# Rework of the sync-engine DMA queue: clearing of the DRAM slot table, and the order of the maxima, key and expert-weight transfers inside the unit loop

A Trainium2 kernel in raw Bass, reviewed for correctness before it was run.

## The reference

~~~python
import numpy as np
import jax
import jax.numpy as jnp
def _softmax(x, axis=-1):
    return jax.nn.softmax(x, axis=axis)
def _gelu(x):
    return jax.nn.gelu(x, approximate=True)
def _silu(x):
    return jax.nn.silu(x)
def _sigmoid(x):
    return jax.nn.sigmoid(x)
def _layernorm(x, axis=-1, eps=1e-05):
    m = jnp.mean(x, axis=axis, keepdims=True)
    v = jnp.var(x, axis=axis, keepdims=True)
    return (x - m) / jnp.sqrt(v + eps)
def _scatter_add(tgt, idx, src, axis=0):
    return tgt.at[idx].add(src)
def _segment_sum(src, seg, n):
    return jax.ops.segment_sum(src, seg, n)
kernel_name = 'mk_recurrent_d1_jaxref_r8_e9e358'
def setup_inputs(seed: int=0):
    np.random.seed(seed)
    _w = jnp.asarray
    def _L0_attn_setup():
        import jax, jax.numpy as jnp
        import numpy as np
        D_MODEL = 128
        NUM_HEADS = 16
        HEAD_DIM = D_MODEL // NUM_HEADS
        WINDOW = 128
        SCALE = HEAD_DIM ** (-0.5)
        key = jax.random.key(seed)
        ks = jax.random.split(key, 5)
        B, S = (2, 256)
        x = jax.random.normal(ks[0], (B, S, D_MODEL), dtype=jnp.float32)
        init = lambda k: jax.random.normal(k, (D_MODEL, D_MODEL), dtype=jnp.float32) * D_MODEL ** (-0.5)
        return {'x': x, 'Wq': init(ks[1]), 'Wk': init(ks[2]), 'Wv': init(ks[3]), 'Wo': init(ks[4])}
    _L0_attn_in = _L0_attn_setup()
    def _L0_ffn_setup():
        import jax, jax.numpy as jnp
        import numpy as np
        E, D, F = (8, 128, 512)
        B, S = (4, 256)
        def _layernorm(x, g, b, eps=1e-05):
            mu = jnp.mean(x, axis=-1, keepdims=True)
            var = jnp.var(x, axis=-1, keepdims=True)
            return (x - mu) * jax.lax.rsqrt(var + eps) * g + b
        key = jax.random.key(seed)
        ks = jax.random.split(key, 5)
        return {'input_features': jax.random.normal(ks[0], (B, S, D), jnp.float32), 'centroids': jax.random.normal(ks[1], (E, D), jnp.float32) * 0.1, 'ln_g': jnp.ones((E, D), jnp.float32), 'ln_b': jnp.zeros((E, D), jnp.float32), 'w1': jax.random.normal(ks[2], (E, F, D), jnp.float32) * (1.0 / np.sqrt(D).astype(np.float32)), 'b1': jnp.zeros((E, F), jnp.float32), 'w2': jax.random.normal(ks[3], (E, D, F), jnp.float32) * (1.0 / np.sqrt(F).astype(np.float32)), 'b2': jnp.zeros((E, D), jnp.float32)}
    _L0_ffn_in = _L0_ffn_setup()
    _d = {'L0_attn_x': _L0_attn_in['x'], 'L0_attn_Wq': _L0_attn_in['Wq'], 'L0_attn_Wk': _L0_attn_in['Wk'], 'L0_attn_Wv': _L0_attn_in['Wv'], 'L0_attn_Wo': _L0_attn_in['Wo'], 'L0_ffn_centroids': _L0_ffn_in['centroids'], 'L0_ffn_ln_g': _L0_ffn_in['ln_g'], 'L0_ffn_ln_b': _L0_ffn_in['ln_b'], 'L0_ffn_w1': _L0_ffn_in['w1'], 'L0_ffn_b1': _L0_ffn_in['b1'], 'L0_ffn_w2': _L0_ffn_in['w2'], 'L0_ffn_b2': _L0_ffn_in['b2']}
    _x0 = _d['L0_attn_x']
    _d['L0_attn_x'] = jax.random.normal(jax.random.fold_in(jax.random.key(seed), 1), (4, 512, 128), dtype=_x0.dtype)
    del _x0
    return _d
def reference(L0_attn_x, L0_attn_Wq, L0_attn_Wk, L0_attn_Wv, L0_attn_Wo, L0_ffn_centroids, L0_ffn_ln_g, L0_ffn_ln_b, L0_ffn_w1, L0_ffn_b1, L0_ffn_w2, L0_ffn_b2):
    def _L0_attn_ref(x, Wq, Wk, Wv, Wo):
        import jax, jax.numpy as jnp
        import numpy as np
        D_MODEL = 128
        NUM_HEADS = 16
        HEAD_DIM = D_MODEL // NUM_HEADS
        WINDOW = 128
        SCALE = HEAD_DIM ** (-0.5)
        B, S, _ = x.shape
        def heads(W):
            return (x @ W.T).reshape(B, S, NUM_HEADS, HEAD_DIM).transpose(0, 2, 1, 3)
        q, k, v = (heads(Wq), heads(Wk), heads(Wv))
        attn = jnp.einsum('bhqd,bhkd->bhqk', q, k) * SCALE
        idx = jnp.arange(S)
        band = jnp.abs(idx[:, None] - idx[None, :]) <= WINDOW
        attn = jnp.where(band[None, None], attn, -jnp.inf)
        attn = jax.nn.softmax(attn, axis=-1)
        out = jnp.einsum('bhqk,bhkd->bhqd', attn, v)
        out = out.transpose(0, 2, 1, 3).reshape(B, S, D_MODEL)
        return out @ Wo.T
    def _L0_ffn_ref(input_features, centroids, ln_g, ln_b, w1, b1, w2, b2):
        import jax, jax.numpy as jnp
        import numpy as np
        E, D, F = (8, 128, 512)
        B, S = (4, 256)
        def _layernorm(x, g, b, eps=1e-05):
            mu = jnp.mean(x, axis=-1, keepdims=True)
            var = jnp.var(x, axis=-1, keepdims=True)
            return (x - mu) * jax.lax.rsqrt(var + eps) * g + b
        Bf, Sf, Df = input_features.shape
        x = input_features.reshape(-1, Df)
        aff = x @ centroids.T
        assign = jnp.argmax(aff, axis=1)
        order = jnp.argsort(assign)
        xs = x[order]
        es = assign[order]
        alpha = jax.nn.sigmoid(jnp.take_along_axis(aff[order], es[:, None], axis=1))
        nE = centroids.shape[0]
        y = jnp.zeros_like(xs)
        for e in range(nE):
            h = _layernorm(xs, ln_g[e], ln_b[e])
            h = jax.nn.relu(h @ w1[e].T + b1[e])
            ye = xs + h @ w2[e].T + b2[e]
            y = y + jnp.where((es == e)[:, None], ye, 0.0)
        out_sorted = alpha * y + (1.0 - alpha) * xs
        inv = jnp.argsort(order)
        return out_sorted[inv].reshape(Bf, Sf, Df)
    x = L0_attn_x
    xn = _layernorm(x, axis=-1)
    s = _L0_attn_ref(xn, L0_attn_Wq, L0_attn_Wk, L0_attn_Wv, L0_attn_Wo)
    g = _silu(_L0_ffn_ref(xn, L0_ffn_centroids, L0_ffn_ln_g, L0_ffn_ln_b, L0_ffn_w1, L0_ffn_b1, L0_ffn_w2, L0_ffn_b2))
    x = x + s * g
    return x
_drawn_inputs = setup_inputs
def setup_inputs(seed=0):
    import zlib
    import numpy as np
    out = dict(_drawn_inputs(seed))
    spreads = {'L0_ffn_ln_g': (1.0, 0.6),
     'L0_ffn_ln_b': (0.0, 0.8),
     'L0_ffn_b1': (0.0, 0.8),
     'L0_ffn_b2': (0.0, 0.8)}
    factors = {}
    for name, (base, spread) in spreads.items():
        noise = np.random.default_rng([zlib.crc32(name.encode()), seed]).standard_normal(out[name].shape)
        drawn = base * np.exp(spread * noise) if base else spread * noise
        out[name] = jnp.asarray(drawn.astype(out[name].dtype))
    for name, factor in factors.items():
        out[name] = (out[name] * factor).astype(out[name].dtype)
    return out
~~~

## The kernel before

This version passed the check below.

Parts that the change does not touch are left out, as marked.

~~~python
from contextlib import ExitStack
import concourse.bass as bass
from concourse import mybir
ALU = mybir.AluOpType
ACT = mybir.ActivationFunctionType
AX = mybir.AxisListType
F32 = mybir.dt.float32
F32R = mybir.dt.float32r
BF16 = mybir.dt.bfloat16
I32 = mybir.dt.int32
U32 = mybir.dt.uint32
P = 128
def build(nc, x, w_attn, small, w_ffn, b2, ident_in, out):
    T, D = x.shape
    B = 4
    S = T // B
    NT = T // P
    QT = S // P
    DH = 8
    H = D // DH
    G = H // 4
    SCALE = DH ** -0.5
    E = b2.shape[0]
    F = 512
    FC = F // P
    EPS = 1e-5
    NS = (T - E) // P + E
    NX = NS + 2
    ROW = D + 1
    UNITS = B * G
    STEPS = UNITS * QT
    LAG = 2
    QRING = 6
    RING = 3
    CLEARS = 4
    WARM = 14
    VW = DH + 1
    ITEMS = 2 * 2 + 2 * 4
    PER_STEP = 3
    AHEAD = 2 * ITEMS - PER_STEP
    CATCH_UP = 3
    MAX_STEPS = (UNITS * ITEMS - AHEAD) // PER_STEP
    FFN_AT = STEPS // 2
    PREFIX_AT = 3
    SEND_AT = PREFIX_AT + 5
    W1W, B1W, W2W = F, FC, FC * D
    O_B1, O_W2, O_B2 = W1W, W1W + B1W, W1W + B1W + W2W
    WW = O_B2 + D
    ST1 = W1W + B1W
    ST2 = W2W + D
    def q_tiles(kt):
        return max(0, kt - 1), min(QT, kt + 2)
    def item_of(n):
        u, i = divmod(n, ITEMS)
        if i < 2:
            return u, 0, (2 * i, 2 * i + 1)
        if i >= ITEMS - 2:
            i -= ITEMS - 2
            return u, QT - 1, (2 * i, 2 * i + 1)
        return u, 1 + (i - 2) // 4, ((i - 2) % 4,)
    def first_item(t):
        return AHEAD + PER_STEP * t - 2 * max(0, CATCH_UP - t)
    tasks = []
    for t in range(-1, STEPS + 8):
        u, kt = divmod(t, QT)
        g, b = u % G, u // G
        if t == -1:
            tasks += [(t, "affinity", 0), (t, "aff_turn", 0), (t, "max_t", 0)]
            continue
        if t == PREFIX_AT:
            tasks.append((t, "prefix", 0))
        if kt == 1 and u + 1 < UNITS:
            tasks.append((t, "max_t", u + 1))
        if kt == 0 and g == 0 and b + 1 < B:
            tasks.append((t, "q_proj", b + 1))
        if kt == 2 and g == 0 and b + 1 < B:
            tasks.append((t, "k_proj", b + 1))
        if kt == 3 and 1 <= u <= UNITS:
            tasks.append((t, "o_turn", u - 1))
        if kt == 0 and g == 1 and b >= 1:
            tasks.append((t, "on_turn", b - 1))
        if kt == 2 and g == 1 and b >= 1:
            tasks.append((t, "wo", b - 1))
    TURNS = (NS + 3) // 4
    assert TURNS == 6 and len({t for t, _, _ in tasks if t >= 0}) == len(tasks) - 3
    number = {(kind, arg): m for m, (_, kind, arg) in enumerate(tasks)}
    END = max(t for t, _, _ in tasks) + 1
    def emptied(kind, arg):
        return number[kind, arg] + 1
    def tasks_at(t):
        return [(kind, arg) for at, kind, arg in tasks if at == t]
    with ExitStack() as ctx:
        def sb(name, shape, dt=F32):
            return ctx.enter_context(nc.sbuf_tensor(name, shape, dt)).ap()
        def sem(name):
            return ctx.enter_context(nc.semaphore(name))
        ident = sb("ident", [P, P])
        before = sb("before", [P, P], BF16)
        ones_b = sb("ones_b", [P, P], BF16)
        xn = sb("xn", [P, NT, D])
        zrow = sb("zrow", [P, NT, ROW])
        xnT = sb("xnT", [P, T])
        wqk = sb("wqk", [P, 4, D])
        features = sb("features", [P, 4, E])
        cent32 = features.rearrange("p n e -> p (n e)")
        lng, lnb = features[:, 1, :], features[:, 2, :]
        wall = sb("wall", [P, E, WW])
        wall_flat = wall.rearrange("p e w -> p (e w)")
        vp = sb("vp", [P, NT * H * VW + 32 - VW])
        qhl = sb("qhl", [P, 2, S], F32R)
        khl = sb("khl", [P, 2, S], F32R)
        qst = sb("qst", [P, QRING, 4, S], F32R)
        kst = sb("kst", [P, 2, G, S], F32R)
        mneg = sb("mneg", [P, 2, 4 * QT])
        mT = sb("mT", [4 * QT, 2, P], F32R)
        probs = sb("probs", [P, RING, 4, 3 * P])
        oT = sb("oT", [P, 2, S])
        rden = sb("rden", [P, 2, QT, 4])
        on = sb("on", [P, QT, D])
        onT = sb("onT", [P, S])
        s0 = sb("s0", [P, QT, D])
        gtmp = sb("gtmp", [P, 2, QT * D])
        stats = sb("stats", [P, NT, 6])
        mv = sb("mv", [P, NT, 2])
        vare = sb("vare", [P, NT])
        rstd = sb("rstd", [P, NT])
        mv2 = sb("mv2", [P, NT, 2])
        rstd2 = sb("rstd2", [P, NT])
        shift2 = mv[:, :, 0]
        mhalf = sb("mhalf", [P, NT])
        pool_ws = sb("pool_ws", [P, 2 * ST1 + 2 * ST2 + 2 * F])
        zs = pool_ws[:, 0:NS * ROW].rearrange("p (j r) -> p j r", r=ROW)
        o = 0
        stage1, stage2, hid = [], [], []
        for par in range(2):
            stage1.append(pool_ws[:, o:o + ST1])
            o += ST1
        for par in range(2):
            stage2.append(pool_ws[:, o:o + ST2])
            o += ST2
        for par in range(2):
            hid.append(pool_ws[:, o:o + F])
            o += F
        zT = sb("zT", [P, NS * P])
        s_of = [s0] + [zT[:, S * (b - 1):S * b].rearrange("p (c d) -> p c d", d=D) for b in range(1, B)]
        dest = sb("dest", [P, NS], I32)
        dest1 = sb("dest1", [P, 2, 1], I32)
        ysb = sb("ysb", [P, 2, D])
# ... lines 149 to 167 left out
        expf = sb("expf", [P, NX])
        tile_gain = aff.rearrange("p c e -> p (c e)")[:, 0:NS]
        tile_bias = aff.rearrange("p c e -> p (c e)")[:, NS:2 * NS]
        expert = sb("expert", [1, NX], I32)
        ps = ctx.enter_context(nc.psum_tensor("ps", [P, 8, 512], F32))
        ST, SM, PV, MISC = 0, 3, 6, 7
        RINGS = SM - ST
        z_dram = nc.dram_tensor("z_dram", (NS * P, ROW), F32, kind="Internal").ap()
        f_dram = nc.dram_tensor("f_dram", (T + NS * P, D), F32, kind="Internal").ap()
# ... lines 177 to 217 left out
        experts_done = sem("experts_done")
        pre_made = sem("pre_made")
        z_cleared = sem("z_cleared")
        var2_done = sem("var2_done")
        rstd2_done = sem("rstd2_done")
        z_done = sem("z_done")
        z_sent = sem("z_sent")
        zs_in = sem("zs_in")
        dest_copied = sem("dest_copied")
        z_turned = sem("z_turned")
        zT_dve = sem("zT_dve")
        zT_act = sem("zT_act")
        gain_made = sem("gain_made")
        w1_staged = sem("w1_staged")
        w2_staged = sem("w2_staged")
        dest_staged = sem("dest_staged")
        sending = sem("sending")
        h_full = sem("h_full")
        h_dve = sem("h_dve")
        h_act = sem("h_act")
        y_full = sem("y_full")
        y_copied = sem("y_copied")
        y_sent = [sem(f"y_sent{r}") for r in range(2)]
        f_in = [sem(f"f_in{b}") for b in range(B)]
        x_again = [sem(f"x_again{b}") for b in range(B)]
        gate_in = sem("gate_in")
        gate_exp = sem("gate_exp")
        gate_rec = sem("gate_rec")
        gate_done = [sem(f"gate_done{b}") for b in range(B)]
        pool_step = sem("pool_step")
        res_done = [sem(f"res_done{b}") for b in range(B)]
        stored = sem("stored")
        def bank(n):
            return ps[:, n, :]
        def gate_at(b):
            return (FFN_AT + 4, FFN_AT + 10, MAX_STEPS - 5, MAX_STEPS - 1)[b]
        def reciprocal_at(b):
            return gate_at(b) + 2 if b in ON_POOL else MAX_STEPS + QT * (b - 2)
        def silu_at(b):
            return reciprocal_at(b) + QT
        ON_POOL = (0, 1)
        ST_MORE = 4 * MAX_STEPS
        def st_bank(n):
            return ST + n % RINGS if n < ST_MORE else ST + n % (2 * RINGS)
        def raw(ap):
            return ap.bitcast(F32)
        def lhs_v(tile, h):
            o = (tile * H + h) * VW
            return vp[:, o:o + 32]
        def s_width(qt):
            lo, hi = q_tiles(qt)
            return (hi - lo) * P
        x_tok = x.rearrange("(c p) d -> p c d", p=P)
        out_tok = out.rearrange("(c p) d -> p c d", p=P)
        f_tok = f_dram[0:T, :].rearrange("(c p) d -> p c d", p=P)
        block = ctx.enter_context(nc.Block())
        @block.sync
        def _(sp):
            def load_x(b):
                sp.dma_start(xn[:, QT * b:QT * (b + 1), :], x_tok[:, QT * b:QT * (b + 1), :]).then_inc(x_in[b], 16)
            load_x(0)
            sp.dma_start(ident[:], ident_in).then_inc(ident_in_s, 16)
            sp.dma_start(wqk, w_attn).then_inc(proj_in, 16)
            for b in range(1, B):
                load_x(b)
            sp.dma_start(features, small).then_inc(small_in, 16)
            def load_x_again(b):
                sp.dma_start(xn[:, QT * b:QT * (b + 1), :], x_tok[:, QT * b:QT * (b + 1), :]).then_inc(x_again[b], 16)
            def q_slots(pair, slots):
                half, r = pair % 2, 2 * pair % QRING
                for slot_n, part in slots:
                    for j in range(4):
                        sp.dma_start(raw(qst[32 * slot_n + 8 * j:32 * slot_n + 8 * j + 8, r:r + 2, j, :]),
                                     raw(qhl[64 * half + 16 * j:64 * half + 16 * j + 16, part, :])
                                     ).then_inc(q_placed[pair % (QRING // 2)], 16)
            def k_slots(b, slots):
                for slot_n, part in slots:
                    sp.dma_start(raw(kst[32 * slot_n:32 * slot_n + 32, b % 2, :, :]),
                                 raw(khl[:, part, :])).then_inc(k_placed[b % 2], 16)
            Q_HI, Q_LO, K_HI, K_LO = [(0, 0), (1, 0)], [(2, 1)], [(0, 0), (2, 0)], [(1, 1)]
            def place_q(pair):
                if pair < QRING // 2:
                    sp.wait_ge(qst_zero, pair + 1)
                else:
                    sp.wait_ge(st_full, 16 * (2 * pair - QRING + 2))
                if pair >= 2:
                    sp.wait_ge(misc_empty, emptied("q_proj", pair // 2))
                else:
                    sp.wait_ge(lo_done, 1)
                q_slots(pair, Q_HI + Q_LO)
            def place_k(b):
                sp.wait_ge(misc_empty, emptied("k_proj", b))
                if b >= 2:
                    sp.wait_ge(st_full, 16 * G * (b - 1))
                k_slots(b, K_HI + K_LO)
            def place_m(u):
                sp.wait_ge(misc_empty, emptied("max_t", u))
                if u >= QRING:
                    sp.wait_ge(st_full, 16 * (u - QRING + 1))
                sp.dma_start(raw(qst[96:97, u % QRING, :, :]), raw(mT[:, u % 2, :])).then_inc(m_placed[u % QRING], 16)
            sp.wait_ge(qst_zero, 1)
            sp.wait_ge(hi_done, 1)
            q_slots(0, Q_HI)
            sp.wait_ge(hi_done, 2)
            k_slots(0, K_HI)
            sp.wait_ge(lo_done, 2)
            q_slots(0, Q_LO)
            k_slots(0, K_LO)
            place_q(1)
            place_m(0)
            place_m(1)
            sp.wait_ge(pre_made, 2)
            def clear_z(part):
                lo, hi = NS * part // CLEARS, NS * (part + 1) // CLEARS
                sp.dma_start(z_dram.rearrange("(j p) r -> p j r", p=P)[:, lo:hi, :], zs[:, lo:hi, :]
                             ).then_inc(z_cleared, 16)
            for u in range(UNITS):
                if u % 2 == 0 and u + 4 < UNITS:
                    place_q(u // 2 + 2)
                if u == 0:
                    clear_z(0)
                    clear_z(1)
                if u % G == 0 and u + G < UNITS:
                    place_k(u // G + 1)
                if u == 0:
                    clear_z(2)
                    clear_z(3)
                if u == E - 1:
                    sp.dma_start(wall[:, :, O_B2:WW], b2.partition_broadcast(P)).then_inc(w_in, 16)
                if u < E:
                    sp.dma_start(wall[:, u, 0:O_B2], w_ffn[:, u, :]).then_inc(w_in, 16)
                if u + 2 < UNITS:
                    place_m(u + 2)
                if u == (SEND_AT + NT) // QT - 1:
                    sp.wait_ge(z_sent, 16 * NT)
                    sp.dma_start(zs, z_dram.rearrange("(j p) r -> p j r", p=P)).then_inc(zs_in, 16)
                for b in range(B):
                    if u == min(silu_at(b) // QT, UNITS) - 1:
                        sp.wait_ge(gate_in, b + 1)
                        load_x_again(b)
                if u == FFN_AT // QT - 1:
                    sp.wait_ge(y_sent[0], 16 * ((NS + 1) // 2))
                    sp.wait_ge(y_sent[1], 16 * (NS // 2))
                    for c in range(B):
                        sp.dma_start(zrow[:, QT * c:QT * (c + 1), 0:D], f_tok[:, QT * c:QT * (c + 1), :]
                                     ).then_inc(f_in[c], 16)
            for b in range(B):
                sp.wait_ge(res_done[b], 1)
                sp.dma_start(out_tok[:, QT * b:QT * (b + 1), :], s_of[b]).then_inc(stored, 16)
            sp.wait_ge(stored, 16 * B)
        @block.tensor
        def _(pe):
            def turn_x(b):
                pe.wait_ge(xn_done, b + 1)
                for c in range(QT):
                    mm = nc.tensor.transpose(ps[:, b, P * c:P * (c + 1)], xn[:, QT * b + c, :], ident[:])
                mm.then_inc(xnT_full, 1)
            def project(dst, w, b):
                return nc.tensor.matmul(dst, wqk[:, w, :], xnT[:, S * b:S * (b + 1)], start=True, stop=True)
            def values(b):
                pe.wait_ge(xnT_done, b + 1)
                if b >= 2:
                    pe.wait_ge(v_done, b - 1)
                for c in range(QT):
                    mm = nc.tensor.matmul(ps[:, 6 + b % 2, P * c:P * (c + 1)],
                                          xnT[:, S * b + P * c:S * b + P * (c + 1)], wqk[:, 2, :],
                                          start=True, stop=True)
                mm.then_inc(v_full, 1)
            def maxima_item(n):
                u, qt, heads = item_of(n)
                b, g, r = u // G, u % G, u % QRING
                lo, hi = q_tiles(qt)
                w = P * (hi - lo)
                if n % ITEMS == 0:
                    pair, nr = u // 2, QRING // 2
                    pe.wait_ge(q_placed[pair % nr], 16 * 12 * (pair // nr + 1))
                    pe.wait_ge(k_placed[b % 2], 16 * 3 * (b // 2 + 1))
                if n >= RINGS:
                    pe.wait_ge(s_max, n - RINGS + 1)
                for i, j in enumerate(heads):
                    mm = nc.tensor.matmul(ps[:, SM + n % RINGS, w * i:w * (i + 1)],
                                          qst[0:96, r, j, P * qt:P * (qt + 1)],
                                          kst[0:96, b % 2, g, P * lo:P * hi], start=True, stop=True)
                mm.then_inc(s_full, 1)
            def score(t, j):
                u, kt = divmod(t, QT)
                b, g = u // G, u % G
                n = 4 * t + j
                lo, hi = q_tiles(kt)
                if n == ST_MORE:
                    pe.wait_ge(s_max, ITEMS * UNITS)
                if kt == 0 and j == 0:
                    pe.wait_ge(m_placed[u % QRING], 16 * (u // QRING + 1))
                    if u == 0:
                        pe.wait_ge(kst_ones, 1)
                if n >= RINGS:
                    ahead = RINGS if n < ST_MORE + 2 * RINGS else 2 * RINGS
                    pe.wait_ge(exp_done, n - ahead + 1)
                nc.tensor.matmul(ps[:, st_bank(n), 0:P * (hi - lo)], kst[0:97, b % 2, g, P * kt:P * (kt + 1)],
                                 qst[0:97, u % QRING, j, P * lo:P * hi], start=True, stop=True).then_inc(st_full, 1)
            def weighted(t):
                u, kt = divmod(t, QT)
                b, g = u // G, u % G
                lo, hi = q_tiles(kt)
                pe.wait_ge(p_masked, t + 1)
                if kt == 0 and u >= 1:
                    pe.wait_ge(pv_copied, u)
                for j in range(4):
                    mm = nc.tensor.matmul(ps[32 * j:32 * j + 32, PV, P * lo:P * hi],
                                          lhs_v(QT * b + kt, 4 * g + j), probs[:, t % RING, j, 0:P * (hi - lo)],
                                          start=(kt == 0), stop=(kt == QT - 1), skip_group_check=True)
                mm.then_inc(pv_done, 1)
            def task(kind, arg):
                m = number[kind, arg]
                if m >= 1:
                    pe.wait_ge(misc_empty, m)
                dst = bank(MISC)
                if kind == "max_t":
                    pe.wait_ge(s_max, ITEMS * (arg + 1))
                    mm = nc.tensor.transpose(dst[0:4 * QT, 0:P], mneg[:, arg % 2, :], ident[:])
                elif kind == "affinity":
                    pe.wait_ge(small_in, 16)
                    for b in range(B):
                        mm = nc.tensor.matmul(dst[32 * b:32 * b + 32, :], cent32, xnT[:, S * b:S * (b + 1)],
                                              start=True, stop=True, skip_group_check=True)
                elif kind == "aff_turn":
                    for qt in range(QT):
                        mm = nc.tensor.transpose(dst[:, P * qt:P * (qt + 1)], oT[:, 1, P * qt:P * (qt + 1)], ident[:])
                elif kind == "prefix":
                    pe.wait_ge(rowtot_done, 1)
                    pe.wait_ge(consts_set, 5)
                    nc.tensor.matmul(dst[:, 0:E], before[:], rowtot[:], start=True, stop=True)
                    mm = nc.tensor.matmul(dst[:, E:2 * E], ones_b[:], rowtot[:], start=True, stop=True)
                elif kind == "q_proj":
                    mm = project(dst, 0, arg)
                elif kind == "k_proj":
                    mm = project(dst, 1, arg)
                elif kind == "o_turn":
# ... lines 456 to 492 left out
            def feed_forward():
# ... lines 494 to 496 left out
                for n in range(TURNS):
                    for c in range(4 * n, min(4 * n + 4, NS)):
                        mm = nc.tensor.transpose(ps[:, n, P * (c % 4):P * (c % 4) + P], zs[:, c, 0:D], ident[:])
                    mm.then_inc(z_turned, 1)
                hidden(0, 0)
# ... lines 502 to 505 left out
                output(1, 1)
                with pe.Fori(1, NS // 2) as i:
                    hidden(2 * i + 1, 1)
                    output(2 * i, 0)
                    hidden(2 * i + 2, 0)
                    output(2 * i + 1, 1)
                output(NS - 1, (NS - 1) % 2)
                pe.wait_ge(y_copied, NS)
            pe.wait_ge(ones_set, 1)
            for _ in range(WARM):
# ... lines 516 to 554 left out
        def _(dve):
# ... lines 556 to 627 left out
            def routing(stage):
# ... lines 629 to 673 left out
                elif stage in (9, 10):
                    picked = gtmp[:, 0, 0:NS * E].rearrange("p (j e) -> p j e", e=E)
                    table, of_tile = ((lng, tile_gain), (lnb, tile_bias))[stage - 9]
                    link(nc.vector.tensor_tensor(picked, starts[:, 0:NS, :],
                                                 table.unsqueeze(1).broadcast_to([P, NS, E]), ALU.mult))
                    link(nc.vector.tensor_reduce(of_tile, picked, AX.X, ALU.add))
                    dve.sem_inc(gain_made, 1)
# ... lines 681 to 709 left out
            def turned_rows(n):
                dve.wait_ge(z_turned, n + 1)
                for c in range(4 * n, min(4 * n + 4, NS)):
                    last = nc.vector.tensor_scalar(zT[:, P * c:P * (c + 1)], ps[:, n, P * (c % 4):P * (c % 4) + P],
                                                   tile_gain[:, c:c + 1], tile_bias[:, c:c + 1], ALU.mult, ALU.add)
                last.then_inc(zT_dve, 1)
            def feed_forward():
# ... lines 717 to 732 left out
                slot_tile(2, 0, 1)
                with dve.Fori(1, NS // 2) as i:
                    slot_tile(2 * i + 1, 1, 2 * i)
                    slot_tile(2 * i + 2, 0, 2 * i + 1)
                copy_y(NS - 1, (NS - 1) % 2)
            nc.vector.memset(oneF[:], 1.0).then_inc(ones_set, 1)
            nc.vector.memset(ones_b[:], 1.0).then_inc(consts_set, 1)
# ... lines 740 to 798 left out
        def _(act):
# ... lines 800 to 817 left out
            def exponentials(t, j):
                u, kt = divmod(t, QT)
                lo, hi = q_tiles(kt)
                n = 4 * t + j
                act.wait_ge(st_full, n + 1)
                if j == 0 and t >= RING:
                    act.wait_ge(pv_done, t - RING + 1)
                nc.scalar.activation(probs[:, t % RING, j, 0:P * (hi - lo)], ps[:, st_bank(n), 0:P * (hi - lo)],
                                     ACT.Exp, scale=SCALE).then_inc(exp_done, 1)
            def copy_pv(u):
# ... lines 828 to 870 left out
            def turned_rows(n):
                act.wait_ge(z_turned, n + 1)
                for c in range(4 * n, min(4 * n + 4, NS)):
                    last = nc.scalar.activation(zT[:, P * c:P * (c + 1)], ps[:, n, P * (c % 4):P * (c % 4) + P],
                                                ACT.Identity, scale=tile_gain[:, c:c + 1], bias=tile_bias[:, c:c + 1])
# ... lines 876 to 894 left out
            for t in range(END + 1):
                if t == FFN_AT:
# ... lines 897 to 906 left out
                    turned_rows(5)
                    with act.Fori(0, (NS - 1) // 2) as i:
                        slot_tile(2 * i + 1, 1)
                        slot_tile(2 * i + 2, 0)
# ... lines 911 to 914 left out
                for j in range(4):
                    if j == 1 and kt == 2 and 1 <= u <= UNITS:
                        copy_pv(u - 1)
                    if t < STEPS:
                        exponentials(t, j)
                if t == 1:
                    act.wait_ge(amax_done, 1)
                    nc.scalar.activation(ea[:], amax[:], ACT.Exp, scale=-1.0).then_inc(ea_done, 1)
                for b in range(B):
                    if t == gate_at(b):
                        act.wait_ge(gate_in, b + 1)
                        nc.scalar.activation(gtmp[:, b % 2, :].rearrange("p (c d) -> p c d", d=D),
                                             zrow[:, QT * b:QT * (b + 1), 0:D], ACT.Exp, scale=-1.0
                                             ).then_inc(gate_exp, 1)
        @block.gpsimd
        def _(pool):
            steps = [0]
            def link(ins):
                steps[0] += 1
                ins.then_inc(pool_step, 1)
                pool.wait_ge(pool_step, steps[0])
            def rsqrt(b, m, v, r, done):
                c = slice(QT * b, QT * (b + 1))
                link(nc.gpsimd.tensor_scalar(v[:, c], m[:, c, 1], EPS, None, ALU.add))
                nc.gpsimd.tensor_tensor(r[:, c], v[:, c], mhalf[:, c], ALU.pow).then_inc(done, 1)
            def mask(t):
                u, kt = divmod(t, QT)
                lo, hi = q_tiles(kt)
                pool.wait_ge(exp_done, 4 * t + 4)
                w = P * (hi - lo)
                last = None
                if kt > 0:
                    v = probs[:, t % RING, :, 0:P]
                    last = nc.gpsimd.affine_select(out=v, in_=v, compare_op=ALU.is_ge, fill=0.0, base=0,
                                                   pattern=[[0, 4], [1, P]], channel_multiplier=-1)
                    if kt == QT - 1:
                        last.then_inc(p_masked, 1)
                if kt < QT - 1:
                    v = probs[:, t % RING, :, w - P:w]
                    nc.gpsimd.affine_select(out=v, in_=v, compare_op=ALU.is_ge, fill=0.0, base=0,
                                            pattern=[[0, 4], [-1, P]], channel_multiplier=1).then_inc(p_masked, 1)
            def send_y(j, par):
                if not isinstance(j, int):
                    pool.wait_ge(y_sent[par], 8 * (j - par))
                elif j >= 2:
                    pool.wait_ge(y_sent[par], 16 * (j // 2))
                nc.gpsimd.tensor_copy(dest1[:, par, :], dest[:, bass.ds(j, 1)]).then_inc(dest_staged, 1)
                pool.wait_ge(dest_staged, j + 1)
                pool.wait_ge(y_copied, j + 1)
                pool.sem_inc(sending, 1)
                nc.gpsimd.indirect_dma_start(
                    out=f_dram, out_offset=bass.IndirectOffsetOnAxis(ap=dest1[:, par, :].bitcast(U32), axis=0),
                    in_=ysb[:, par, :], in_offset=None).then_inc(y_sent[par], 16)
            def feed_forward():
                send_y(0, 0)
                send_y(1, 1)
                with pool.Fori(1, NS // 2) as i:
                    send_y(2 * i, 0)
                    send_y(2 * i + 1, 1)
                send_y(NS - 1, (NS - 1) % 2)
            nc.gpsimd.memset(mhalf[:], -0.5).then_inc(pool_step, 1)
            steps[0] += 1
            pool.wait_ge(pool_step, steps[0])
            def clear_q(r):
                nc.gpsimd.memset(raw(qst[:, 2 * r:2 * r + 2, :, :]), 0.0).then_inc(qst_zero, 1)
            def first_rstd(b):
                pool.wait_ge(var_done, b + 1)
                rsqrt(b, mv, vare, rstd, rstd_done)
            clear_q(0)
            first_rstd(0)
            clear_q(1)
            for b in range(1, B):
                first_rstd(b)
            pool.wait_ge(rstd_done, B)
            nc.gpsimd.memset(raw(kst[96:97, :, :, :]), 1.0).then_inc(kst_ones, 1)
            pool.wait_ge(kst_ones, 1)
            pool.wait_ge(var2_done, B)
            link(nc.gpsimd.tensor_scalar(vare[:], mv2[:, :, 1], EPS, None, ALU.add))
            link(nc.gpsimd.tensor_tensor(rstd2[:], vare[:], mhalf[:], ALU.pow))
            link(nc.gpsimd.tensor_tensor(shift2[:], mv2[:, :, 0], rstd2[:], ALU.mult))
            nc.gpsimd.tensor_scalar(shift2[:], shift2[:], -1.0, None, ALU.mult).then_inc(rstd2_done, 1)
            clear_q(2)
            link(nc.gpsimd.memset(before[:], 1.0))
            nc.gpsimd.affine_select(out=before[:], in_=before[:], compare_op=ALU.is_gt, fill=0.0, base=0,
                                    pattern=[[1, P]], channel_multiplier=-1).then_inc(consts_set, 1)
            nc.gpsimd.iota(firstw[:], [[-1, E]], base=E, channel_multiplier=0,
                           allow_small_or_imprecise_dtypes=True).then_inc(consts_set, 1)
            pool.wait_ge(consts_set, 3)
            nc.gpsimd.iota(starts[:], [[P, NX], [0, E]], base=0, channel_multiplier=0,
                           allow_small_or_imprecise_dtypes=True).then_inc(consts_set, 1)
            pool.wait_ge(consts_set, 4)
            nc.gpsimd.iota(zrow[:, :, D:ROW].bitcast(I32), [[P, NT], [0, 1]], base=0, channel_multiplier=1
                           ).then_inc(consts_set, 1)
            nc.gpsimd.memset(zs[:, :, 0:D], 0.0).then_inc(pre_made, 1)
            nc.gpsimd.iota(zs[:, :, D:ROW].bitcast(I32), [[P, NS], [0, 1]], base=T, channel_multiplier=1
                           ).then_inc(pre_made, 1)
            for t in range(END + 1):
                if t < STEPS:
                    if t == FFN_AT:
                        feed_forward()
                    mask(t)
                c = t - SEND_AT
                if 0 <= c < NT:
                    if c == 0:
                        pool.wait_ge(slots_done, 1)
                        pool.wait_ge(z_done, NT)
                        pool.wait_ge(z_cleared, 16 * CLEARS)
                        pool.wait_ge(consts_set, 5)
                    nc.gpsimd.indirect_dma_start(
                        out=z_dram, out_offset=bass.IndirectOffsetOnAxis(ap=slot[:, c:c + 1].bitcast(U32), axis=0),
                        in_=zrow[:, c, :], in_offset=None).then_inc(z_sent, 16)
                if t == FFN_AT - 1:
                    pool.wait_ge(zs_in, 16)
                    nc.gpsimd.tensor_copy(dest[:].unsqueeze(2), zs[:, :, D:ROW].bitcast(I32)).then_inc(dest_copied, 1)
                    pool.wait_ge(dest_copied, 1)
                for b in range(B):
                    zb = zrow[:, QT * b:QT * (b + 1), 0:D]
                    gt = gtmp[:, b % 2, :].rearrange("p (c d) -> p c d", d=D)
                    if t == gate_at(b) - 3:
                        pool.wait_ge(f_in[b], 16)
                        pool.wait_ge(alpha_done, 1)
                        al = alpha[:, QT * b:QT * (b + 1)].unsqueeze(2).broadcast_to([P, QT, D])
                        link(nc.gpsimd.tensor_tensor(zb, zb, al, ALU.mult))
                    if t == gate_at(b) - 2:
                        nc.gpsimd.tensor_tensor(zb, zb, xn[:, QT * b:QT * (b + 1), :], ALU.add).then_inc(gate_in, 1)
                    if t == silu_at(b) and b in ON_POOL:
                        pool.wait_ge(gate_rec, QT * (b + 1))
                        nc.gpsimd.tensor_tensor(zb, zb, gt, ALU.mult).then_inc(gate_done[b], 1)
                    if b in ON_POOL:
                        sv = s_of[b]
                        if t == silu_at(b) + 1:
                            pool.wait_ge(misc_empty, emptied("wo", b))
                            pool.wait_ge(gate_done[b], 1)
                            link(nc.gpsimd.tensor_tensor(sv, sv, zb, ALU.mult))
                        if t == silu_at(b) + 3:
                            pool.wait_ge(x_again[b], 16)
                            nc.gpsimd.tensor_tensor(sv, sv, xn[:, QT * b:QT * (b + 1), :], ALU.add
                                                    ).then_inc(res_done[b], 1)
_INS = ["x", "w_attn", "small", "w_ffn", "b2", "ident_in"]
def kernel(**inputs):
    import numpy as np
    import concourse.bacc as bacc
    from concourse.bass_utils import run_bass_kernel_spmd as run
    a = {k.split("_", 1)[1]: np.asarray(v) for k, v in inputs.items()}
    x = a["attn_x"]
    E, F, D = a["ffn_w1"].shape
    wq = a["attn_Wq"].reshape(2, 2, 4, 8, D).transpose(0, 2, 3, 1, 4).reshape(D, D)
    wk = a["attn_Wk"].reshape(4, 4, 8, D).transpose(1, 2, 0, 3).reshape(D, D)
    w1 = a["ffn_w1"].transpose(2, 0, 1)
    b1 = a["ffn_b1"].reshape(E, F // 128, 128).transpose(2, 0, 1)
    w2 = a["ffn_w2"].reshape(E, D, F // 128, 128).transpose(3, 0, 2, 1).reshape(128, E, F // 128 * D)
    laid = {
        "x": x.reshape(-1, D),
        "w_attn": np.stack([w.T for w in (wq, wk, a["attn_Wv"], a["attn_Wo"])], 1),
        "small": np.stack([a["ffn_centroids"].T, a["ffn_ln_g"].T, a["ffn_ln_b"].T, a["ffn_centroids"].T], 1),
        "w_ffn": np.concatenate([w1, b1, w2], 2),
        "b2": a["ffn_b2"],
        "ident_in": np.eye(128, dtype=np.float32),
    }
    nc = bacc.Bacc("TRN2", target_bir_lowering=False, num_devices=1)
    arrays, args = {}, []
    for name in _INS:
        v = np.ascontiguousarray(laid[name])
        arrays[f"in_{name}_dram"] = v
        args.append(nc.dram_tensor(f"in_{name}_dram", v.shape, mybir.dt.from_np(v.dtype), kind="ExternalInput").ap())
    args.append(nc.dram_tensor("out_0_dram", (x.shape[0] * x.shape[1], D), F32, kind="ExternalOutput").ap())
    build(nc, *args)
    r = run(nc, [arrays], core_ids=[0])
    return r.results[0]["out_0_dram"].reshape(x.shape)
~~~

## The change

The change simplifies how `z_dram` is cleared. The four partial clears spread through unit 0 become one transfer of the whole `zs` tile, issued as soon as Pool has prepared it, and Pool waits for a single completion of 16. In the unit loop `place_m(u + 2)` moves ahead of the key placement and the weight loads, so the small latency-critical row of maxima no longer queues behind large transfers.

~~~diff
--- before.py
+++ after.py
@@ -31,9 +31,8 @@
     STEPS = UNITS * QT
     LAG = 2
     QRING = 6
     RING = 3
-    CLEARS = 4
     WARM = 14
     VW = DH + 1
     ITEMS = 2 * 2 + 2 * 4
     PER_STEP = 3
@@ -324,31 +323,22 @@
             q_slots(0, Q_LO)
             k_slots(0, K_LO)
             place_q(1)
             place_m(0)
+            sp.wait_ge(pre_made, 2)
+            sp.dma_start(z_dram.rearrange("(j p) r -> p j r", p=P), zs).then_inc(z_cleared, 16)
             place_m(1)
-            sp.wait_ge(pre_made, 2)
-            def clear_z(part):
-                lo, hi = NS * part // CLEARS, NS * (part + 1) // CLEARS
-                sp.dma_start(z_dram.rearrange("(j p) r -> p j r", p=P)[:, lo:hi, :], zs[:, lo:hi, :]
-                             ).then_inc(z_cleared, 16)
             for u in range(UNITS):
                 if u % 2 == 0 and u + 4 < UNITS:
                     place_q(u // 2 + 2)
-                if u == 0:
-                    clear_z(0)
-                    clear_z(1)
+                if u + 2 < UNITS:
+                    place_m(u + 2)
                 if u % G == 0 and u + G < UNITS:
                     place_k(u // G + 1)
-                if u == 0:
-                    clear_z(2)
-                    clear_z(3)
                 if u == E - 1:
                     sp.dma_start(wall[:, :, O_B2:WW], b2.partition_broadcast(P)).then_inc(w_in, 16)
                 if u < E:
                     sp.dma_start(wall[:, u, 0:O_B2], w_ffn[:, u, :]).then_inc(w_in, 16)
-                if u + 2 < UNITS:
-                    place_m(u + 2)
                 if u == (SEND_AT + NT) // QT - 1:
                     sp.wait_ge(z_sent, 16 * NT)
                     sp.dma_start(zs, z_dram.rearrange("(j p) r -> p j r", p=P)).then_inc(zs_in, 16)
                 for b in range(B):
@@ -1017,9 +1007,9 @@
                 if 0 <= c < NT:
                     if c == 0:
                         pool.wait_ge(slots_done, 1)
                         pool.wait_ge(z_done, NT)
-                        pool.wait_ge(z_cleared, 16 * CLEARS)
+                        pool.wait_ge(z_cleared, 16)
                         pool.wait_ge(consts_set, 5)
                     nc.gpsimd.indirect_dma_start(
                         out=z_dram, out_offset=bass.IndirectOffsetOnAxis(ap=slot[:, c:c + 1].bitcast(U32), axis=0),
                         in_=zrow[:, c, :], in_offset=None).then_inc(z_sent, 16)
~~~

## The check

The check is the build for the chip, then a run in the instruction-level simulator with its race detector on. The run must end, and the outputs must be finite and agree with the reference within bounds. The ways it can end:

A. it passes
B. a data race: two accesses to the same memory (SBUF, PSUM or DRAM) that nothing orders, a PSUM bank conflict among them
C. a semaphore race: a wait that different increments can meet, or an increment or clear that is not ordered with a wait and can change what the wait sees
D. deadlock or hang: instructions wait on each other for ever, whether the build finds the cycle, the simulator stops, or the run times out
E. NaN or inf turns up in an output or on the way
F. wrong values: finite, but they differ from the reference by more than the check allows
G. a read of memory that was never written or still holds another tile's data, or an access out of bounds
H. the build refuses the kernel: no space, an operand or instruction that the hardware rules do not allow, or a check of the builder such as low-precision accumulation
I. the chip stops the program with an error

## The review, before the run

Sizes: QT = 4, G = 4, UNITS = 16, STEPS = 64, E = 8, NT = 16, NS = 23, FFN_AT = 32, QRING = 6.

**Order of the SP queue (most risk).** SP executes its waits in program order, so each wait holds back every DMA after it. `place_m(u + 2)` begins with `sp.wait_ge(misc_empty, emptied("max_t", u))`, and it now stands before `sp.dma_start(wall[:, u, 0:O_B2], ...)`. Weight load u therefore cannot be issued until `max_t` u+2 has left the MISC bank.

The task list places `max_t` u+1 at `kt == 1` of unit u, so `max_t` k is at step 4(k−1)+1:
- u = 0: `max_t` 2, t = 5.
- u = 6: `max_t` 8, t = 29.
- u = 7: `max_t` 9, t = 33.

The feed-forward is inserted at t = 32: Pool and ACT show `if t == FFN_AT` ahead of `mask(t)` and `exponentials(t, j)`. PE's FFN must also precede its step-33 tasks. It writes transposes into banks 0 to 5, the score and maxima rings. ACT cannot drain step 32's scores until it leaves its own FFN, which needs `z_turned`. Also, `max_t` 9 needs `s_max` ≥ 120, and `first_item(33)` = 120, so its last items belong to step 32.

At u = 7, SP thus waits for a task that PE reaches only after the FFN. Behind that wait sit the b2 load (`u == E - 1`) and `wall[:, 7]`. The FFN picks experts at run time, so it must have all nine `w_in` loads (144) before its first dynamic weight read. SP would stop at 7 × 16 = 112. That closes a cycle: SP waits for `max_t` 9, PE is inside the FFN waiting for staged weights, and the stager waits for `w_in`.

The old order issued b2 and `wall[:, 7]` before `place_m(9)`. The last wait ahead of them was `max_t` 8 at t = 29, three steps before the FFN. The `w_in` wait is in omitted lines, but the earlier version could not be correct without one.

**`place_k` after `place_m`.** `place_k(1)` now follows `max_t` 2 (t = 5). PE first needs `k_placed[1]` at item 48, which is t = 9. `place_k(2)` follows `max_t` 6 (t = 21) and is needed at item 96, t = 25. `place_k(3)` has the same spacing. These are later but not circular.

**`place_m` without `place_k`'s waits before it.** `place_m(6)` overwrites ring slot 0. Its own `st_full` ≥ 16 covers unit 0's reads, so no ordering is lost.

**`pre_made` before `place_m(1)`.** Unit 1's first score is t = 4. With LAG = 2, PE already needs `mask(0)` by about t = 2, and Pool reaches it only after `pre_made`. There is no new cycle. `mT` parity 1 is next overwritten by `max_t` 3, at t = 9.

**Single clear.** `zs` is complete at `pre_made` = 2, from two Pool increments. One DMA adds 16, and Pool waits for 16 before the first scatter. The reload of `zs` still waits for `z_sent` = 256. The full-shape access pattern is the one the reload already uses.

**`zs` load and `f_in` loads.** The `zs` load at u = 5 already followed `place_m(7)` (t = 25), so it is unchanged. The `y_sent` wait at u = 7 is after `place_m(9)` in both versions.

**Races, bounds, numerics.** No arithmetic, tile shape or PSUM bank changes. The remaining SP moves delay transfers or keep their own guards.

Least trust: `place_m(u + 2)` ahead of the weight loads at u = 7.

A 6%, B 2%, C 1%, D 88%, E 0.5%, F 1%, G 1%, H 0.3%, I 0.2%.

Forecast: D.

## The result

The version deadlocked.

~~~text
DeadlockException: Deadlock detected!
simulate(): machine quiescent with 21 timeline(s) still parked — deadlock:
  core 0 I-1176: parked on DeviceAcquire { device: Engine { engine: PE, component: WAIT_STAGE }, role: OTHER, parts: DeviceParts { mask: 65535, mode: 0 } }
  core 0 I-1176: parked on SemWait { wait: SyncWait { sync_type: semaphore, id: 165, ant_name: Some("w1_staged"), wait_mode: sem_ge_imm, wait_value: Some(1), wait_reg: None }, receive_overhead_ns: 29 }
  core 0 I-1177: parked on DeviceAcquire { device: Engine { engine: PE, component: WAIT_STAGE }, role: OTHER, parts: DeviceParts { mask: 65535, mode: 0 } }
  core 0 I-1178: parked on DeviceAcquire { device: Engine { engine: PE, component: WAIT_STAGE }, role: OTHER, parts: DeviceParts { mask: 65535, mode: 0 } }
  core 0 I-1179: parked on DeviceAcquire { device: Engine { engine: PE, component: WAIT_STAGE }, role: OTHER, parts: DeviceParts { mask: 65535, mode: 0 } }
  core 0 I-1182: parked on DeviceAcquire { device: Engine { engine: PE, component: WAIT_STAGE }, role: OTHER, parts: DeviceParts { mask: 65535, mode: 0 } }
  core 0 I-190: parked on SemWait { wait: SyncWait { sync_type: semaphore, id: 143, ant_name: Some("misc_empty"), wait_mode: sem_ge_imm, wait_value: Some(27), wait_reg: None }, receive_overhead_ns: 0 }
  core 0 I-4024: parked on SemWait { wait: SyncWait { sync_type: semaphore, id: 173, ant_name: Some("y_copied"), wait_mode: sem_ge_imm, wait_value: Some(1), wait_reg: None }, receive_overhead_ns: 8 }
  core 0 I-4219: parked on SemWait { wait: SyncWait { sync_type: semaphore, id: 107, ant_name: Some("w_in"), wait_mode: sem_ge_imm, wait_value: Some(144), wait_reg: None }, receive_overhead_ns: 11 }
  core 0 I-4235: parked on SemWait { wait: SyncWait { sync_type: semaphore, id: 107, ant_name: Some("w_in"), wait_mode: sem_ge_imm, wait_value: Some(144), wait_reg: None }, receive_overhead_ns: 4 }
  Core 0: SP waits for ACT, ACT waits for SP.
  The program has branches, so an instruction said to be still to come may never run.
  Core 0: SP is stuck at I-190 (EventSemaphore, just before kernel.py:316): misc_empty (Sem143) is 24 and must be >= 27. ACT I-3558 (Activation, kernel.py:844) would add 1, but comes 67 instructions after I-4235, where ACT is stuck; 24 more instructions would add to it.
  Core 0: ACT is stuck at I-4235 (FusedRegOps, just before kernel.py:859): w_in (Sem107) is 112 and must be >= 144. SP I-192 (DMACopy, kernel.py:338) would add 16, but comes 2 instructions after I-190, where SP is stuck; 1 more instruction would add to it.
[cut]
~~~

## The repair

A later version passed the same check. Against the failing version:

~~~diff
--- before.py
+++ after.py
@@ -324,26 +324,26 @@
             k_slots(0, K_LO)
             place_q(1)
             place_m(0)
             sp.wait_ge(pre_made, 2)
             sp.dma_start(z_dram.rearrange("(j p) r -> p j r", p=P), zs).then_inc(z_cleared, 16)
             place_m(1)
             for u in range(UNITS):
                 if u % 2 == 0 and u + 4 < UNITS:
                     place_q(u // 2 + 2)
+                if u == E - 1:
+                    sp.dma_start(wall[:, :, O_B2:WW], b2.partition_broadcast(P)).then_inc(w_in, 16)
+                if u < E:
+                    sp.dma_start(wall[:, u, 0:O_B2], w_ffn[:, u, :]).then_inc(w_in, 16)
                 if u + 2 < UNITS:
                     place_m(u + 2)
                 if u % G == 0 and u + G < UNITS:
                     place_k(u // G + 1)
-                if u == E - 1:
-                    sp.dma_start(wall[:, :, O_B2:WW], b2.partition_broadcast(P)).then_inc(w_in, 16)
-                if u < E:
-                    sp.dma_start(wall[:, u, 0:O_B2], w_ffn[:, u, :]).then_inc(w_in, 16)
                 if u == (SEND_AT + NT) // QT - 1:
                     sp.wait_ge(z_sent, 16 * NT)
                     sp.dma_start(zs, z_dram.rearrange("(j p) r -> p j r", p=P)).then_inc(zs_in, 16)
                 for b in range(B):
                     if u == min(silu_at(b) // QT, UNITS) - 1:
                         sp.wait_ge(gate_in, b + 1)
                         load_x_again(b)
                 if u == FFN_AT // QT - 1:
                     sp.wait_ge(y_sent[0], 16 * ((NS + 1) // 2))
~~~

## Which parts matter

Each of these was run through the same check:

- only the part of the repair at lines 333 to 333 (from `if u + 2 < UNITS:`) of the failing version: failed with a data race ("RaceCondition: Single-core race (core 0) / WRITE(wall) without proper synchronization with prior op WRITE(wall) that updates w_in to 16, but this WRITE only waited on w_in >= 0. Both are SDMA packets (numbered per (queue, engine) ring, over the whole run, in the order their producers registered them): prior is packets on HWDGE queue of SP (qSPDynamicHW) engines 0,1,2,3,4,5,6,7,8,9,10,11,12,13,14,15 (#49 on engine 0); current is packets on HWDGE queue of SP (qSPDynamicHW) engines 0,1,2,3,4,5,6,7,8,9,10,11,12,13,14,15 (#54 on engine 0): same ring (engine 0")
- only the part of the repair at lines 337 to 340 (from `if u == E - 1:`) of the failing version: deadlocked, as before

## Why

The fault is the place of `place_m(u + 2)` in SP's unit loop. It now stands before the b2 load and `sp.dma_start(wall[:, u, 0:O_B2], w_ffn[:, u, :])`. `place_m` begins with `sp.wait_ge(misc_empty, emptied("max_t", u))`, and SP issues nothing behind an unmet wait.

**SP's waits.** Counting the task list gives the values.
- `max_t` 8 (t = 29) has number 23, so `emptied` is 24.
- It is followed by `o_turn` 6 (t = 31, number 24), `q_proj` 3 (t = 32, number 25) and `max_t` 9 (t = 33, number 26).
- `emptied("max_t", 9)` is therefore 27.

At u = 6, `place_m(8)` needs 24, which is reached. At u = 7 there is no `place_q` or `place_k`, so `place_m(9)` comes first and needs 27. The tool shows exactly this: I-190 on `misc_empty`, which "is 24 and must be >= 27".

**What SP still owes.** Units 0 to 6 have each loaded one expert, so `w_in` is 7 × 16 = 112. The wait is for 9 × 16 = 144. The two missing transfers are b2 (`u == E - 1`, kernel.py:338) and `wall[:, 7]`. Both stand behind I-190 in SP's code.

**ACT's order.** ACT's feed-forward stands at `if t == FFN_AT:`, t = 32. It is stuck at I-4235, waiting for `w_in` ≥ 144. The increment of `misc_empty` that the tool names, I-3558, comes 67 instructions later in ACT's code.

The cycle is then closed. SP at `place_m(9)` waits for VectorE to empty `o_turn` 6, `q_proj` 3 and `max_t` 9, which comes after VectorE's own `w_in` wait. VectorE and ACT, each at its `w_in` wait, wait for SP's later loads. The other printed waits fit this cycle. PE is parked on `w1_staged` ≥ 1. The wait on `y_copied` ≥ 1 matches Pool's `pool.wait_ge(y_copied, j + 1)` for j = 0.

In the older order b2 and `wall[:, 7]` came before `place_m(9)`. The last `place_m` wait ahead of them was 24, for a task three steps before the feed-forward.

**The repair.** It moves b2 and the expert loads back ahead of `place_m(u + 2)`. At u = 7, SP issues both before it waits for 27, so `w_in` can reach 144 whether or not that wait is met. The cycle's edge is removed, so this is a cure and not a silenced check.

The two part runs do not separate a smaller cure, because the repair is one move cut in half.
- With only the insertion, the loads appear twice per unit. The run ended with a race between two unordered writes of `wall`, and says nothing about the deadlock.
- With only the deletion, no load adds to `w_in` at all. The run deadlocked.

Both halves are needed.

**Not involved.** The repaired version keeps the single clear of `z_dram`, Pool's wait for 16, the `pre_made` wait before `place_m(1)`, and `place_m` ahead of `place_k`. It passes with all of them. The loads now also precede `place_k`, but no `place_k` is called at u = 7.

**Not settled.** The helpers that wait on `w_in` and that raise `misc_empty` are in omitted lines. Moving only the u = 7 loads ahead of `place_m(9)` should break the same cycle (not run).

## On a chip

The kernel would hang on a chip too, since SP and ACT each stop in program order at a semaphore wait that, by the tool's account, waits for the other's later instructions. This rests on the code and the tool's wait list, and on the Trainium skill's "Debugging Trainium Hangs", which names unsatisfiable semaphore waits as a cause of hangs; no chip run is shown.

## The review in hindsight

The review forecast the right outcome and found both stuck waits, SP's on `misc_empty` and the one on `w_in`. It drew the cycle through PE and an unnamed stager, whereas the cycle that the tool prints is SP and ACT alone. The deciding step was to date each wait that had moved ahead of a load: "`max_t` 9, t = 33" against a feed-forward inserted at t = 32. The review then counted what would stay unissued: "SP would stop at 7 × 16 = 112", against 144. Both numbers appear in the tool message.

The `w_in` wait and the exact position of PE's feed-forward were in omitted lines. The review inferred the wait from the run-time choice of experts and from the earlier version having to be correct, and PE's position from the banks its transposes write and from ACT's order. It said that lines were omitted for `w_in` alone.

It put the obstacle at `max_t` 9 itself. The run shows `misc_empty` three short, at 24, so the emptying of `o_turn` 6 from step 31 was also still outstanding. SP stops at the same wait either way, but the link that the tool prints is ACT's increment, not PE's reaching `max_t` 9. Its clearance of the single clear and of `place_m` ahead of `place_k` is borne out, as the passing version keeps both.

## What to carry to other kernels

When a DMA call that begins with a semaphore wait is moved earlier in one engine's queue, list every transfer it now stands in front of. For each trip, find the step at which the wait can be met and the step at which those transfers are needed. Check above all the trips next to a phase that needs all of the loads at once: a wait tied to a task after that phase must not stand before a load the phase consumes. Testing half of a move, the insertion or the deletion alone, says little about the fault.
